# A change to a kernel

A Trainium2 kernel in raw Bass. Each change is traced through the code before it is run; then its result is given, and at the end why.

## The kernel

This version passes the check below.

~~~python
from contextlib import ExitStack
import concourse.bass as bass
from concourse import mybir
F32 = mybir.dt.float32
F32R = mybir.dt.float32r
I32 = mybir.dt.int32
ALU = mybir.AluOpType
ACT = mybir.ActivationFunctionType
P = 128
QUAD = 32
PER = P // QUAD
TILES = 2
BANK = 512
NUM_TABLES = 26
SELECTED = [3, 5, 7, 9, 11, 13, 6]
EXTRA = 4
def runs(features):
    out, i = [], 0
    while i < len(features):
        step = features[i + 1] - features[i] if i + 1 < len(features) else 1
        step = step if step > 0 else 1
        n = 1
        while i + n < len(features) and features[i + n] - features[i + n - 1] == step:
            n += 1
        out.append((i, features[i], step, n))
        i += n
    return out
def dlrm_kernel(nc: bass.Bass, dense, ids, selected_ids, tables, W1, b1, W2, b2, W3, out):
    B, D = dense.shape
    NT = len(tables)
    F = NT + 1
    H1, H2 = W1.shape[1], W2.shape[1]
    PAIRS = F * (F - 1) // 2
    MACRO = TILES * P
    NM = B // MACRO
    KC = next(k for k in range(1, 9) if PAIRS % k == 0 and PAIRS // k <= P)
    KP = PAIRS // KC
    N1, N2 = H1 // P, H2 // P
    GROUPS = MACRO // PER
    first_pair = [f * F - f * (f + 1) // 2 for f in range(F)]
    assert D == P and F <= QUAD and MACRO <= BANK and (N1, N2) == (4, 2)
    NS = len(SELECTED)
    SROWS = tables[SELECTED[0]].shape[0]
    VC = 8
    VK = SROWS // VC
    assert all(tables[f].shape[0] == SROWS for f in SELECTED) and VK * VC == SROWS and VK <= P
    HALF = VC // 2
    ID_PARTS = [range(0, 2), range(2, NS)]
    HOTS = 2
    RAWS = P * QUAD // (VC * D)
    PARTS = ("hi", "lo")
    selected_features = [f + 1 for f in SELECTED]
    gathered_features = [f for f in range(F) if f not in selected_features]
    assert gathered_features[0] == 0
    quads = [gathered_features[i:i + 4] for i in range(0, len(gathered_features), 4)]
    feature_groups = [quads, quads[:-1] + [quads[-1][:2], quads[-1][2:]] if NS % 2 else quads]
    extra_features = selected_features[NS - EXTRA:]
    extra_groups = [extra_features[i:i + 4] for i in range(0, EXTRA, 4)]
    UNIT_BANKS = 2
    PER_BANK = 4
    UNIT = UNIT_BANKS * PER_BANK
    UNITS = P // PER // UNIT
    SW = PER * F
    EARLY = 2
    def is_last(m):
        return isinstance(m, int) and m == NM - 1
    def num_selected(m):
        return NS - EXTRA if is_last(m) else NS
    def groups(m, t):
        return feature_groups[t] + (extra_groups if is_last(m) else [])
    def x_order(m):
        def group(t, g0, g1=None):
            return [("rows", t, g) for g in range(len(groups(m, t)))[g0:g1]]
        def table(*js):
            return [("table", j) for j in js if not is_last(m) and j < num_selected(m + 1)]
        return (group(0, EARLY, 4) + table(0) + group(0, 4) + table(1, 2) + group(1, 0, 4) + table(3)
                + group(1, 4, 5) + table(4) + group(1, 5) + table(5, 6, 7)
                + [("next rows", 0, g) for g in range(EARLY) if not is_last(m)])
    X_USES = len(x_order(0))
    assert X_USES % 2 == 0
    def x_before(m, k, i=None):
        first = NS + EARLY + k - (EXTRA if is_last(m) else 0)
        return m * X_USES + first if i is None else m * (X_USES // 2) + (first + 1 - i) // 2
    def x_use(m, *step):
        if step[:2] == ("rows", 0) and step[2] < EARLY:
            return step[2] - EARLY
        if isinstance(m, int) and m < 0:
            return X_USES - EARLY - NS + step[1]
        return x_order(m).index(step)
    def x_bank_of(m, k):
        return (NS + EARLY + k - (EXTRA if is_last(m) else 0)) % 2
    def x_end(m, t):
        return x_use(m, "rows", t, len(groups(m, t)) - 1) + 1
    assert F % 2 == 1 and 2 * GROUPS == P
    pair_banks = [list(range(f, min(f + 8, F - 1), 2)) for f in range(0, F - 1, 8)]
    Q_CHUNK = len(pair_banks)
    Q_H1 = Q_CHUNK + KC
    Q_H2 = Q_H1 + N1
    Q_Y = Q_H2 + N2
    T_USES = Q_Y + 1
    assert T_USES % 2 == 0
    def tail_at(m, q):
        if is_last(m):
            return q % 4, m * (T_USES // 2) + (q // 4 + 1) if q % 4 < 2 else q // 4
        return q % 2, m * (T_USES // 2) + (q // 2 + 1)
    with ExitStack() as ctx:
        def sb(name, shape, dt=F32):
            return ctx.enter_context(nc.sbuf_tensor(name, shape, dt))
        def ps(name, shape):
            return ctx.enter_context(nc.psum_tensor(name, shape, F32))
        def sem(name):
            return ctx.enter_context(nc.semaphore(name))
        ident = sb("ident", [P, P])
        ids_sb = sb("ids_sb", [P, B // P, NT], I32)
        idx = [sb(f"idx{t}", [P, NT], I32) for t in range(TILES)]
        rows = [sb(f"rows{t}", [P, len(gathered_features), D]) for t in range(TILES)]
        x = [sb(f"x{t}", [D, P, QUAD]) for t in range(TILES)]
        dense_new = sb("dense_new", [D, PER, GROUPS])
        dense_t = [sb(f"dense_t_{part}", [D, PER, GROUPS], F32R) for part in PARTS]
        gram = sb("gram", [P, F, GROUPS])
        pairs = sb("pairs", [GROUPS, PER, PAIRS])
        pairs_t = sb("pairs_t", [KP, 2, KC, MACRO], F32R)
        w1d = [sb(f"w1d_{part}", [P, H1], F32R) for part in PARTS]
        w1p = [sb(f"w1p_{part}", [KP, KC, H1], F32R) for part in PARTS]
        w2 = [sb(f"w2_{part}", [P, N1, H2], F32R) for part in PARTS]
        w3 = sb("w3", [P, N2])
        bias1 = sb("bias1", [P, N1])
        bias2 = sb("bias2", [P, N2])
        h1_new = sb("h1_new", [P, 2, MACRO])
        h1 = sb("h1", [P, 2, N1, MACRO], F32R)
        h2 = sb("h2", [P, N2, MACRO])
        y = sb("y", [GROUPS, NM, PER])
        table_hi = [sb(f"table_hi{j}", [VK, VC, D], F32R) for j in range(NS)]
        table_lo = [sb(f"table_lo{j}", [VK, VC, D], F32R) for j in range(NS)]
        picked = sb("picked", [D, NS, MACRO])
        x_flat = x[1][:].rearrange("d b f -> d (b f)")
        RAW = VC * D
        table_raw = [x_flat[0:VK, i * RAW:(i + 1) * RAW].rearrange("k (c d) -> k c d", c=VC) for i in range(RAWS)]
        w1p_raw = sb("w1p_raw", [KP, KC, H1])
        w2_raw = gram[:].rearrange("p f g -> p (f g)")[:, 0:N1 * H2].rearrange("p (c n) -> p c n", c=N1)
        w1a_raw = h1_new[:].rearrange("p a b -> p (a b)")
        w1b_raw = h2[:].rearrange("p c b -> p (c b)")
        assert N1 * H2 <= F * GROUPS and 2 * MACRO == H1 == N2 * MACRO
        picked_flat = picked[:].rearrange("d j b -> d (j b)")
        extra_at = [(NS - EXTRA) * MACRO + t * EXTRA * D for t in range(TILES)]
        extra_rows = [picked_flat[:, a:a + EXTRA * D].rearrange("p (j d) -> p j d", j=EXTRA) for a in extra_at]
        row_i = sb("row_i", [P, VC], I32)
        row_f = sb("row_f", [P, VC])
        ids_all = sb("ids_all", [P, NS, MACRO], I32)
        hot = [sb(f"hot{i}", [VK, VC, MACRO], F32R) for i in range(HOTS)]
        x_ps = [ps(f"x_ps{i}", [P, 4, P]) for i in range(2)]
        gram_ps = [ps(f"gram_ps{i}", [P, UNIT_BANKS, BANK]) for i in range(2)]
        tail_ps = [ps(f"tail_ps{i}", [P, BANK]) for i in range(2)]
        tail_banks = tail_ps + [b[:].rearrange("p a b -> p (a b)") for b in x_ps]
        ids_loaded = [sem("ids_loaded_first"), sem("ids_loaded_rest")]
        dense_loaded = [sem(f"dense_loaded{t}") for t in range(TILES)]
        weights_loaded = sem("weights_loaded")
        raw_loaded = [sem(f"raw_loaded{i}") for i in range(RAWS)]
        hi_ready = sem("hi_ready")
        lo_ready = sem("lo_ready")
        ids_all_loaded = [sem(f"ids_all_loaded{h}") for h in range(2)]
        iota_ready = sem("iota_ready")
        rows_ready = sem("rows_ready")
        ident_ready = sem("ident_ready")
        pads_ready = sem("pads_ready")
        w_summed = sem("w_summed")
        w_hi_ready = [sem("w_hi_ready_act"), sem("w_hi_ready_dve")]
        w_lo_ready = sem("w_lo_ready")
        idx_ready = sem("idx_ready")
        extra_gathered = [[sem(f"extra_gathered{t}_{g}") for g in range(len(extra_groups))] for t in range(TILES)]
        gathers_begun = sem("gathers_begun")
        gathered = [[sem(f"gathered{t}_{g}") for g in range(len(feature_groups[t]))] for t in range(TILES)]
        hot_ready = sem("hot_ready")
        x_filled = sem("x_filled")
        x_moved = [sem(f"x_moved{i}") for i in range(2)]
        joined = [sem(f"joined{t}") for t in range(TILES)]
        dense_hi_kept = sem("dense_hi_kept")
        dense_kept = sem("dense_kept")
        pairs_hi_moved = sem("pairs_hi_moved")
        h1_moved = sem("h1_moved")
        h1_split = sem("h1_split")
        gram_filled = sem("gram_filled")
        gram_moved = [sem("gram_moved_act"), sem("gram_moved_dve")]
        tail_begun = sem("tail_begun")
        tail_filled = sem("tail_filled")
        tail_moved = [sem(f"tail_moved{i}") for i in range(4)]
        stored = sem("stored")
        def wait_tail_moved(eng, m, q):
            i, n = tail_at(m, q)
            eng.wait_ge(tail_moved[i], n + 1)
        def wait(eng, s, value):
            if not isinstance(value, int) or value > 0:
                eng.wait_ge(s, value)
        block = ctx.enter_context(nc.Block())
        @block.sync
        def _(sp):
            def load_dense(m, t):
                sp.dma_start(rows[t][:, 0, :], dense[bass.ds((m * TILES + t) * P, P), :]).then_inc(dense_loaded[t], 16)
            def load_ids_all(m, h):
                js = slice(ID_PARTS[h][0], ID_PARTS[h][-1] + 1)
                src = selected_ids[js, bass.ds(m * MACRO, MACRO)]
                sp.dma_start(ids_all[:, js, :], src.partition_broadcast(P)).then_inc(ids_all_loaded[h], 16)
            def load_weights():
                sp.dma_start(w1a_raw, W1[0:D, :]).then_inc(weights_loaded, 16)
                sp.dma_start(w1b_raw, W1[D + PAIRS:, :]).then_inc(weights_loaded, 16)
                sp.dma_start(w1p_raw[:],
                             W1[D:D + PAIRS, :].rearrange("(c k) n -> k c n", k=KP)).then_inc(weights_loaded, 16)
                sp.dma_start(w2_raw, W2.rearrange("(c p) n -> p c n", p=P)).then_inc(weights_loaded, 16)
                sp.dma_start(w3[:], W3.rearrange("(c p) o -> p (c o)", p=P),
                             allow_slow_non_contiguous=True).then_inc(weights_loaded, 16)
                sp.dma_start(bias1[:], b1.rearrange("(c p) -> p c", p=P),
                             allow_slow_non_contiguous=True).then_inc(weights_loaded, 16)
                sp.dma_start(bias2[:], b2.rearrange("(c p) -> p c", p=P),
                             allow_slow_non_contiguous=True).then_inc(weights_loaded, 16)
            def load_ids(t0, t1, loaded):
                src = ids[t0 * P:t1 * P, :].rearrange("(t p) f -> p t f", p=P)
                sp.dma_start(ids_sb[:, t0:t1, :], src).then_inc(loaded, 16)
            load_ids(0, TILES, ids_loaded[0])
            load_ids_all(0, 0)
            for j in range(NS):
                if j >= RAWS:
                    sp.wait_ge(hi_ready, j - RAWS + 1)
                    sp.wait_ge(lo_ready, j - RAWS + 1)
                src = tables[SELECTED[j]].rearrange("(k c) d -> k c d", c=VC)
                sp.dma_start(table_raw[j % RAWS], src).then_inc(raw_loaded[j % RAWS], 16)
                if j == 1:
                    load_ids_all(0, 1)
                if j == RAWS - 1:
                    load_ids(TILES, B // P, ids_loaded[1])
                    for t in range(TILES):
                        load_dense(0, t)
                if j == NS - 2:
                    load_weights()
            def next_inputs(m):
                for h in range(2):
                    sp.wait_ge(hot_ready, (m - 1) * (2 * NS) + 2 * (ID_PARTS[h][-1] + 1))
                    load_ids_all(m, h)
                for t in range(TILES):
                    sp.wait_ge(x_filled, x_before(m - 1, x_end(m - 1, t)))
                    load_dense(m, t)
            with sp.Fori(1, NM - 1) as m:
                next_inputs(m)
            next_inputs(NM - 1)
            i, n = tail_at(NM - 1, Q_Y)
            sp.wait_ge(tail_moved[i], n + 1)
            sp.dma_start(out.rearrange("(m g s) o -> g m (s o)", m=NM, s=PER), y[:]).then_inc(stored, 16)
            sp.wait_ge(stored, 16)
        @block.gpsimd
        def _(pool):
            def gather(m, t):
                if isinstance(m, int) and m == 0:
                    pool.wait_ge(ids_loaded[0], 16)
                    ids_t = ids_sb[:, t, :]
                else:
                    pool.wait_ge(idx_ready, (m - 1) * TILES + (t + 1))
                    pool.sem_inc(gathers_begun, 1)
                    ids_t = idx[t]
                for g, features in enumerate(feature_groups[t]):
                    for f in features:
                        if f > 0:
                            gather_table(rows[t][:, gathered_features.index(f), :], f - 1, ids_t, gathered[t][g])
            def gather_table(dst, table, ids_t, done):
                pool.indirect_dma_start(
                    out=dst, out_offset=None, in_=tables[table],
                    in_offset=bass.IndirectOffsetOnAxis(ap=ids_t[:, table:table + 1], axis=0)).then_inc(done, 16)
            def gather_extra(t):
                for g, features in enumerate(extra_groups):
                    for f in features:
                        gather_table(extra_rows[t][:, extra_features.index(f), :], f - 1, idx[t], extra_gathered[t][g])
            pool.iota(row_i[:], pattern=[[1, VC]], base=0, channel_multiplier=VC).then_inc(iota_ready, 1)
            pool.memset(ident[:], 0.0).then_inc(ident_ready, 1)
            pool.wait_ge(ident_ready, 1)
            pool.affine_select(out=ident[:], in_=ident[:], compare_op=ALU.not_equal, fill=1.0, base=0,
                               pattern=[[-1, P]], channel_multiplier=1).then_inc(ident_ready, 1)
            for t in range(TILES):
                gather(0, t)
            with pool.Fori(1, NM - 1) as m:
                for t in range(TILES):
                    gather(m, t)
            gather(NM - 1, 0)
            pool.wait_ge(joined[1], NM - 1)
            pool.sem_inc(gathers_begun, 1)
            gather_extra(0)
            gather(NM - 1, 1)
            gather_extra(1)
        @block.tensor
        def _(pe):
            def x_bank(m, k):
                i = x_bank_of(m, k)
                wait(pe, x_moved[i], x_before(m, k, i))
                return x_ps[i]
            def transposes(m, t, g0, g1):
                for g in range(g0, g1):
                    features = groups(m, t)[g]
                    extra = g - len(feature_groups[t])
                    if extra < 0:
                        pe.wait_ge(gathered[t][g], (m + 1) * 16 * sum(f > 0 for f in features))
                    else:
                        pe.wait_ge(extra_gathered[t][extra], 16 * len(features))
                    if features[0] == 0:
                        pe.wait_ge(dense_loaded[t], (m + 1) * 16)
                    bank = x_bank(m, x_use(m, "rows", t, g))
                    for j, f in enumerate(features):
                        if extra < 0:
                            src = rows[t][:, gathered_features.index(f), :]
                        else:
                            src = extra_rows[t][:, extra_features.index(f), :]
                        last = pe.transpose(bank[:, j, :], src, ident[:])
                    last.then_inc(x_filled, 1)
            def select(m, j):
                if j >= num_selected(m + 1):
                    return
                first = isinstance(m, int) and m < 0
                if first:
                    pe.wait_ge(hi_ready, j + 1)
                bank = x_bank(m, x_use(m, "table", j))[:].rearrange("p a b -> p (a b)")[:, 0:MACRO]
                steps = [(c, part) for c in range(VC) for part in PARTS]
                if first:
                    steps.sort(key=lambda step: step[1])
                for n, (c, part) in enumerate(steps):
                    if c % HALF == 0 and part == "hi":
                        pe.wait_ge(hot_ready, (m + 1) * (2 * NS) + (2 * j + c // HALF + 1))
                    if first and n == VC:
                        pe.wait_ge(lo_ready, j + 1)
                    table = table_hi if part == "hi" else table_lo
                    last = pe.matmul(bank, table[j][:, c, :], hot[j % HOTS][:, c, :],
                                     start=(n == 0), stop=(n == len(steps) - 1))
                last.then_inc(x_filled, 1)
            def gram_products(m, t, u):
                if u == 0:
                    if isinstance(m, int) and m == 0:
                        pe.wait_ge(pads_ready, t + 1)
                    for i in range(2):
                        pe.wait_ge(x_moved[i], x_before(m, x_end(m, t), i))
                    pe.wait_ge(joined[t], m + 1)
                k = t * UNITS + u
                for e in range(2):
                    wait(pe, gram_moved[e], m * (TILES * UNITS) + (k - 1))
                for i in range(UNIT):
                    a = PER * (u * UNIT + i)
                    last = pe.matmul(
                        gram_ps[k % 2][:, i // PER_BANK, (i % PER_BANK) * SW:(i % PER_BANK + 1) * SW],
                        x[t][:, a:a + PER, :], x[t][:, a:a + PER, 0:F], start=True, stop=True)
                last.then_inc(gram_filled, 1)
            def tail_bank(m, q):
                i, n = tail_at(m, q)
                wait(pe, tail_moved[i], n)
                return tail_banks[i]
            def tail_ready(m, q):
                for earlier in range(max(0, q - (4 if is_last(m) else 2)), q):
                    wait_tail_moved(pe, m, earlier)
            def pair_transposes(m, q0, q1):
                if q0 == 0:
                    for e in range(2):
                        pe.wait_ge(gram_moved[e], (m + 1) * (TILES * UNITS))
                for q in range(q0, q1):
                    bank = tail_bank(m, q)
                    for j, f in enumerate(pair_banks[q]):
                        last = pe.transpose(bank[:, j * P:(j + 1) * P],
                                            gram[:, f:f + 2, :].rearrange("p f g -> p (f g)"), ident[:])
                    last.then_inc(tail_filled, 1)
            def chunk_transposes(m, c0, c1):
                for c in range(c0, c1):
                    tail_ready(m, sum(first_pair[fs[0]] < (c + 1) * KP for fs in pair_banks))
                    bank = tail_bank(m, Q_CHUNK + c)
                    pe.sem_inc(tail_begun, 1)
                    for s in range(PER):
                        last = pe.transpose(bank[0:KP, s * GROUPS:(s + 1) * GROUPS],
                                            pairs[:, s, c * KP:(c + 1) * KP], ident[0:GROUPS, 0:GROUPS])
                    last.then_inc(tail_filled, 1)
            def add_product(bank, w, v, start=False, stop=False):
                pe.matmul(bank, w[0], v[0], start=start, stop=False)
                pe.matmul(bank, w[0], v[1], start=False, stop=False)
                return pe.matmul(bank, w[1], v[0], start=False, stop=stop)
            def layer1(m, n):
                bank = tail_bank(m, Q_H1 + n)[:, 0:MACRO]
                cols = slice(n * P, (n + 1) * P)
                pe.wait_ge(dense_kept, m + 1)
                add_product(bank, [w[:, cols] for w in w1d], [v[:].rearrange("p s g -> p (s g)") for v in dense_t],
                            start=True)
                for c in range(KC):
                    wait_tail_moved(pe, m, Q_CHUNK + c)
                    last = add_product(bank, [w[:, c, cols] for w in w1p], [pairs_t[:, i, c, :] for i in range(2)],
                                       stop=(c == KC - 1))
                last.then_inc(tail_filled, 1)
            def layer2(m, n):
                bank = tail_bank(m, Q_H2 + n)[:, 0:MACRO]
                cols = slice(n * P, (n + 1) * P)
                for c in range(N1):
                    pe.wait_ge(h1_split, 1 + m * N1 + (c + 1))
                    last = add_product(bank, [w[:, c, cols] for w in w2], [h1[:, i, c, :] for i in range(2)],
                                       start=(c == 0), stop=(c == N1 - 1))
                last.then_inc(tail_filled, 1)
            def layer3(m):
                tail_ready(m, Q_Y)
                bank = tail_bank(m, Q_Y)
                for s in range(PER):
                    for c in range(N2):
                        last = pe.matmul(bank[0:GROUPS, s:s + 1], h2[:, c, s * GROUPS:(s + 1) * GROUPS],
                                         w3[:, c:c + 1], start=(c == 0), stop=(c == N2 - 1))
                last.then_inc(tail_filled, 1)
            def macro_tile(m, before, ahead):
                transposes(m, 0, EARLY, 3)
                if before:
                    pair_transposes(m - 1, 0, 1)
                transposes(m, 0, 3, 4)
                if before:
                    pair_transposes(m - 1, 1, 2)
                if ahead:
                    select(m, 0)
                if before:
                    pair_transposes(m - 1, 2, Q_CHUNK)
                transposes(m, 0, 4, len(groups(m, 0)))
                if ahead:
                    select(m, 1)
                if before:
                    chunk_transposes(m - 1, 0, 2)
                if ahead:
                    select(m, 2)
                gram_products(m, 0, 0)
                if before:
                    chunk_transposes(m - 1, 2, KC)
                for u in range(1, UNITS):
                    transposes(m, 1, u - 1, u)
                    gram_products(m, 0, u)
                    if before:
                        layer1(m - 1, u - 1)
                transposes(m, 1, 3, 4)
                if ahead:
                    select(m, 3)
                if before:
                    layer1(m - 1, 3)
                transposes(m, 1, 4, 5)
                if ahead:
                    select(m, 4)
                transposes(m, 1, 5, len(feature_groups[1]))
                if before:
                    layer2(m - 1, 0)
                transposes(m, 1, len(feature_groups[1]), len(groups(m, 1)))
                if is_last(m):
                    layer2(m - 1, 1)
                gram_products(m, 1, 0)
                if before and not is_last(m):
                    layer2(m - 1, 1)
                gram_products(m, 1, 1)
                if ahead:
                    select(m, 5)
                if before:
                    layer3(m - 1)
                if ahead:
                    select(m, 6)
                gram_products(m, 1, 2)
                if ahead:
                    select(m, 7)
                if not is_last(m):
                    transposes(m + 1, 0, 0, 1)
                gram_products(m, 1, 3)
                if not is_last(m):
                    transposes(m + 1, 0, 1, EARLY)
            for j in range(NS):
                select(-1, j)
            pe.wait_ge(ident_ready, 2)
            transposes(0, 0, 0, EARLY)
            macro_tile(0, False, True)
            pe.wait_ge(w_lo_ready, 3)
            with pe.Fori(1, NM - 2) as m:
                macro_tile(m, True, True)
            macro_tile(NM - 2, True, True)
            macro_tile(NM - 1, True, False)
            pair_transposes(NM - 1, 0, Q_CHUNK)
            chunk_transposes(NM - 1, 0, KC)
            for n in range(N1):
                layer1(NM - 1, n)
            for n in range(N2):
                layer2(NM - 1, n)
            layer3(NM - 1)
        def gram_quadrants(copy, e, k):
            for s in (2 * e, 2 * e + 1):
                rows_s = slice(QUAD * s, QUAD * (s + 1))
                src = gram_ps[k % 2][rows_s, :, 0:PER_BANK * SW]
                src = src.rearrange("p b (i s f) -> p b i s f", s=PER, f=F)[:, :, :, s, :]
                dst = gram[rows_s, :, k * UNIT:(k + 1) * UNIT]
                last = copy(dst.rearrange("p f (b i) -> p b i f", b=UNIT_BANKS), src)
            return last
        def pair_columns(copy, m, q):
            for j, f0 in enumerate(pair_banks[q]):
                for i in range(2):
                    f = f0 + i
                    block_f = tail_banks[tail_at(m, q)[0]][i * GROUPS:(i + 1) * GROUPS, j * P:(j + 1) * P]
                    n = F - 1 - f
                    last = copy(pairs[:, :, first_pair[f]:first_pair[f] + n],
                                block_f.rearrange("p (s f) -> p s f", f=QUAD)[:, :, f + 1:F])
            return last
        @block.scalar
        def _(act):
            def copy(dst, src):
                return act.activation(dst, src, ACT.Copy)
            def transposes(m, t, g0, g1):
                for g in range(g0, g1):
                    features = groups(m, t)[g]
                    k = x_use(m, "rows", t, g)
                    bank = x_bank_of(m, k)
                    act.wait_ge(x_filled, x_before(m, k + 1))
                    if g == 0:
                        wait(act, dense_kept, m)
                        copy(dense_new[:, :, t * QUAD:(t + 1) * QUAD],
                             x_ps[bank][:, 0, :].rearrange("p (g s) -> p s g", s=PER))
                    for i, f, step, n in runs(features):
                        last = copy(x[t][:, :, f:f + (n - 1) * step + 1:step],
                                    x_ps[bank][:, i:i + n, :].rearrange("p f b -> p b f"))
                    last.then_inc(x_moved[bank], 1)
                    if g == len(feature_groups[t]) - 1 and not is_last(m):
                        index(m + 1, t)
            def index(m, t):
                copy(idx[t][:], ids_sb[:, m * TILES + t, :]).then_inc(idx_ready, 1)
            def select(m, j):
                if j >= num_selected(m + 1):
                    return
                if not (isinstance(m, int) and m < 0):
                    act.wait_ge(joined[1], m + 1)
                k = x_use(m, "table", j)
                bank = x_bank_of(m, k)
                act.wait_ge(x_filled, x_before(m, k + 1))
                src = x_ps[bank][:].rearrange("p a b -> p (a b)")[:, 0:MACRO]
                copy(picked[:, j, :], src).then_inc(x_moved[bank], 1)
            def join(m, t):
                wait(act, gram_filled, (m - 1) * (TILES * UNITS) + (t + 1) * UNITS)
                for i in range(2):
                    act.wait_ge(x_moved[i], x_before(m, -EARLY, i))
                for i, f, step, n in runs(selected_features[:num_selected(m)]):
                    last = copy(x[t][:, :, f:f + (n - 1) * step + 1:step],
                                picked[:, i:i + n, t * P:(t + 1) * P].rearrange("p f b -> p b f"))
                last.then_inc(joined[t], 1)
            def keep_dense(m):
                for t in range(TILES):
                    k = x_use(m, "rows", t, 0)
                    act.wait_ge(x_moved[x_bank_of(m, k)], x_before(m, k + 1, x_bank_of(m, k)))
                copy(dense_t[0][:], dense_new[:]).then_inc(dense_hi_kept, 1)
            def gram_products(m, t, u):
                k = t * UNITS + u
                act.wait_ge(gram_filled, m * (TILES * UNITS) + (k + 1))
                gram_quadrants(copy, 0, k).then_inc(gram_moved[0], 1)
            def pair_transposes(m, q):
                act.wait_ge(tail_filled, m * T_USES + (q + 1))
                pair_columns(copy, m, q).then_inc(tail_moved[tail_at(m, q)[0]], 1)
            def chunk_transposes(m, c0, c1):
                for c in range(c0, c1):
                    q = Q_CHUNK + c
                    act.wait_ge(tail_filled, m * T_USES + (q + 1))
                    copy(pairs_t[:, 0, c, :], tail_banks[tail_at(m, q)[0]][0:KP, 0:MACRO]).then_inc(pairs_hi_moved, 1)
            def layer1(m, n):
                q = Q_H1 + n
                act.wait_ge(tail_filled, m * T_USES + (q + 1))
                act.wait_ge(h1_split, m * N1 + n)
                bank = tail_at(m, q)[0]
                src = tail_banks[bank][:, 0:MACRO]
                act.activation(h1_new[:, n % 2, :], src, ACT.Relu, bias=bias1[:, n:n + 1]).then_inc(h1_moved, 1)
                act.activation(h1[:, 0, n, :], src, ACT.Relu, bias=bias1[:, n:n + 1]).then_inc(tail_moved[bank], 1)
            def layer2(m, n):
                q = Q_H2 + n
                act.wait_ge(tail_filled, m * T_USES + (q + 1))
                bank = tail_at(m, q)[0]
                act.activation(h2[:, n, :], tail_banks[bank][:, 0:MACRO], ACT.Relu,
                               bias=bias2[:, n:n + 1]).then_inc(tail_moved[bank], 1)
            def layer3(m):
                act.wait_ge(tail_filled, m * T_USES + (Q_Y + 1))
                bank = tail_at(m, Q_Y)[0]
                copy(y[:, m, :], tail_banks[bank][0:GROUPS, 0:PER]).then_inc(tail_moved[bank], 1)
            def macro_tile(m, before, ahead):
                transposes(m, 0, EARLY, 3)
                if before:
                    pair_transposes(m - 1, 0)
                transposes(m, 0, 3, 4)
                if not before:
                    act.wait_ge(lo_ready, NS)
                join(m, 1)
                if ahead:
                    select(m, 0)
                if before:
                    pair_transposes(m - 1, 2)
                transposes(m, 0, 4, len(groups(m, 0)))
                if ahead:
                    select(m, 1)
                if before:
                    chunk_transposes(m - 1, 0, 2)
                if ahead:
                    select(m, 2)
                if not before:
                    act.wait_ge(w_lo_ready, 1)
                gram_products(m, 0, 0)
                if before:
                    chunk_transposes(m - 1, 2, KC)
                for u in range(1, UNITS):
                    transposes(m, 1, u - 1, u)
                    gram_products(m, 0, u)
                    if before:
                        layer1(m - 1, u - 1)
                transposes(m, 1, 3, 4)
                if ahead:
                    select(m, 3)
                if before:
                    layer1(m - 1, 3)
                else:
                    copy(w1p[0][:], w1p_raw[:]).then_inc(w_hi_ready[0], 1)
                transposes(m, 1, 4, 5)
                if ahead:
                    select(m, 4)
                transposes(m, 1, 5, len(feature_groups[1]))
                if before:
                    layer2(m - 1, 0)
                transposes(m, 1, len(feature_groups[1]), len(groups(m, 1)))
                if is_last(m):
                    layer2(m - 1, 1)
                gram_products(m, 1, 0)
                keep_dense(m)
                if before and not is_last(m):
                    layer2(m - 1, 1)
                gram_products(m, 1, 1)
                if ahead:
                    select(m, 5)
                if before:
                    layer3(m - 1)
                if ahead:
                    select(m, 6)
                gram_products(m, 1, 2)
                if ahead:
                    select(m, 7)
                    join(m + 1, 0)
                if not is_last(m):
                    transposes(m + 1, 0, 0, 1)
                gram_products(m, 1, 3)
                if not is_last(m):
                    transposes(m + 1, 0, 1, EARLY)
            act.nop().then_inc(tail_moved[0], 1)
            for j in range(NS):
                act.wait_ge(raw_loaded[j % RAWS], 16 * (j // RAWS + 1))
                copy(table_hi[j][:], table_raw[j % RAWS]).then_inc(hi_ready, 1)
                if j > 0:
                    select(-1, j - 1)
            act.wait_ge(weights_loaded, 16 * 7)
            copy(w2[0][:], w2_raw).then_inc(w_hi_ready[0], 1)
            select(-1, NS - 1)
            act.wait_ge(ids_loaded[1], 16)
            join(0, 0)
            transposes(0, 0, 0, EARLY)
            macro_tile(0, False, True)
            act.wait_ge(w_lo_ready, 3)
            with act.Fori(1, NM - 2) as m:
                macro_tile(m, True, True)
            macro_tile(NM - 2, True, True)
            macro_tile(NM - 1, True, False)
            for q in range(0, Q_CHUNK, 2):
                pair_transposes(NM - 1, q)
            chunk_transposes(NM - 1, 0, KC)
            for n in range(N1):
                layer1(NM - 1, n)
            for n in range(N2):
                layer2(NM - 1, n)
            layer3(NM - 1)
        @block.vector
        def _(dve):
            def copy(dst, src):
                return dve.tensor_copy(dst, src)
            def low_part(lo, whole, hi):
                return dve.tensor_tensor(lo, whole, hi.bitcast(F32), ALU.subtract)
            def selected(m, j):
                if isinstance(m, int) and m == 0:
                    return j + 1
                return x_before(m - 1, x_use(m - 1, "table", j) + 1)
            def build_hot(m, j, c0=0, c1=VC):
                if j >= num_selected(m):
                    return
                if c0 == 0:
                    dve.wait_ge(ids_all_loaded[0 if j in ID_PARTS[0] else 1], (m + 1) * 16)
                    if j >= HOTS:
                        dve.wait_ge(x_filled, selected(m, j - HOTS))
                    elif not (isinstance(m, int) and m == 0):
                        dve.wait_ge(x_filled, selected(m - 1, NS - 1 - (NS - 1 - j) % HOTS))
                for c in range(c0, c1):
                    last = dve.tensor_scalar(hot[j % HOTS][:, c, :], ids_all[0:VK, j, :],
                                             row_f[0:VK, c:c + 1], None, ALU.is_equal)
                    if c % HALF == HALF - 1:
                        last.then_inc(hot_ready, 1)
            def keep_dense(m):
                dve.wait_ge(dense_hi_kept, m + 1)
                low_part(dense_t[1][:], dense_new[:], dense_t[0][:]).then_inc(dense_kept, 1)
            def gram_products(m, k):
                dve.wait_ge(gram_filled, m * (TILES * UNITS) + (k + 1))
                gram_quadrants(copy, 1, k).then_inc(gram_moved[1], 1)
            def pair_transposes(m, q):
                dve.wait_ge(tail_filled, m * T_USES + (q + 1))
                pair_columns(copy, m, q).then_inc(tail_moved[tail_at(m, q)[0]], 1)
            def chunk_transposes(m, c0, c1):
                for c in range(c0, c1):
                    q = Q_CHUNK + c
                    dve.wait_ge(pairs_hi_moved, m * KC + (c + 1))
                    bank = tail_at(m, q)[0]
                    low_part(pairs_t[:, 1, c, :], tail_banks[bank][0:KP, 0:MACRO],
                             pairs_t[:, 0, c, :]).then_inc(tail_moved[bank], 1)
            def layer1(m, n):
                dve.wait_ge(h1_moved, m * N1 + (n + 1))
                wait_tail_moved(dve, m, Q_H1 + n)
                low_part(h1[:, 1, n, :], h1_new[:, n % 2, :], h1[:, 0, n, :]).then_inc(h1_split, 1)
            def macro_tile(m, before, ahead):
                hots = build_hot if ahead else lambda *a: None
                hots(m + 1, 0, 0, HALF)
                if before:
                    gram_products(m - 1, TILES * UNITS - 1)
                hots(m + 1, 0, HALF, VC)
                hots(m + 1, 1, 0, HALF)
                if before:
                    pair_transposes(m - 1, 1)
                hots(m + 1, 1, HALF, VC)
                if before:
                    pair_transposes(m - 1, 3)
                hots(m + 1, 2)
                if before:
                    chunk_transposes(m - 1, 0, 2)
                else:
                    split_layer2()
                gram_products(m, 0)
                if before:
                    chunk_transposes(m - 1, 2, KC)
                gram_products(m, 1)
                if before:
                    layer1(m - 1, 0)
                hots(m + 1, 3, 0, HALF)
                gram_products(m, 2)
                if before:
                    layer1(m - 1, 1)
                hots(m + 1, 3, HALF, VC)
                gram_products(m, 3)
                if before:
                    layer1(m - 1, 2)
                hots(m + 1, 4)
                if before:
                    layer1(m - 1, 3)
                else:
                    split_layer1()
                hots(m + 1, 5, 0, HALF)
                gram_products(m, UNITS)
                keep_dense(m)
                hots(m + 1, 5, HALF, VC)
                gram_products(m, UNITS + 1)
                hots(m + 1, 6)
                hots(m + 1, 7)
                gram_products(m, UNITS + 2)
            def split_layer2():
                dve.wait_ge(w_hi_ready[0], 1)
                low_part(w2[1][:], w2_raw, w2[0][:]).then_inc(w_lo_ready, 1)
                dve.wait_ge(w_lo_ready, 1)
            def split_layer1():
                dve.wait_ge(lo_ready, NS)
                dve.memset(x[1][:, :, F:QUAD], 0.0).then_inc(pads_ready, 1)
                dve.tensor_tensor(w1a_raw, w1a_raw, w1b_raw, ALU.add).then_inc(w_summed, 1)
                dve.wait_ge(w_summed, 1)
                copy(w1d[0][:], w1a_raw).then_inc(w_hi_ready[1], 1)
                dve.wait_ge(w_hi_ready[0], 2)
                low_part(w1p[1][:], w1p_raw[:], w1p[0][:]).then_inc(w_lo_ready, 1)
                dve.wait_ge(w_hi_ready[1], 1)
                low_part(w1d[1][:], w1a_raw, w1d[0][:]).then_inc(w_lo_ready, 1)
            dve.nop().then_inc(tail_moved[1], 1)
            dve.nop().then_inc(h1_split, 1)
            dve.memset(x[0][:, :, F:QUAD], 0.0).then_inc(pads_ready, 1)
            dve.wait_ge(iota_ready, 1)
            copy(row_f[:], row_i[:]).then_inc(rows_ready, 1)
            dve.wait_ge(rows_ready, 1)
            def split_table(j):
                dve.wait_ge(hi_ready, j + 1)
                low_part(table_lo[j][:], table_raw[j % RAWS], table_hi[j][:]).then_inc(lo_ready, 1)
            for j in range(HOTS):
                build_hot(0, j)
            for j in range(HOTS):
                split_table(j)
            for j in range(HOTS, NS):
                build_hot(0, j)
                split_table(j)
            macro_tile(0, False, True)
            with dve.Fori(1, NM - 2) as m:
                macro_tile(m, True, True)
            macro_tile(NM - 2, True, True)
            macro_tile(NM - 1, True, False)
            gram_products(NM - 1, TILES * UNITS - 1)
            for q in range(1, Q_CHUNK, 2):
                pair_transposes(NM - 1, q)
            chunk_transposes(NM - 1, 0, KC)
            for n in range(N1):
                layer1(NM - 1, n)
_INS = (["r_dense_features", "ids"] + [f"tbl_{f}" for f in range(NUM_TABLES)]
        + ["W_top1", "b_top1", "W_top2", "b_top2", "W_top3"])
def kernel(**inputs):
    import numpy as _np
    import concourse.bacc as _bacc
    from concourse import mybir as _mybir
    from concourse.bass_utils import run_bass_kernel_spmd as _run
    nc = _bacc.Bacc("TRN2", target_bir_lowering=False, num_devices=1)
    given = {name: _np.ascontiguousarray(inputs[name]) for name in _INS}
    given["selected_ids"] = _np.ascontiguousarray(given["ids"].T[SELECTED])
    arrays, aps = {}, {}
    for name, a in given.items():
        arrays[f"in_{name}_dram"] = a
        aps[name] = nc.dram_tensor(f"in_{name}_dram", a.shape, _mybir.dt.from_np(a.dtype), kind="ExternalInput").ap()
    batch = inputs["r_dense_features"].shape[0]
    out = nc.dram_tensor("out_0_dram", (batch, 1), _mybir.dt.float32, kind="ExternalOutput").ap()
    dlrm_kernel(nc, aps["r_dense_features"], aps["ids"], aps["selected_ids"],
                [aps[f"tbl_{f}"] for f in range(NUM_TABLES)],
                aps["W_top1"], aps["b_top1"], aps["W_top2"], aps["b_top2"], aps["W_top3"], out)
    r = _run(nc, [arrays], core_ids=[0])
    return r.results[0]["out_0_dram"]
~~~

## The check

Each version is built for the chip and then run in the instruction-level simulator with its race detector on. The run must end, and the outputs must be finite and agree with the reference within bounds. A version can fail by a data race, a semaphore race, a deadlock, NaN or inf, wrong values, a read of memory that it has not written, or a refusal by the build. The simulator fills memory that was never written with NaN and refuses most reads of bytes that still belong to an earlier tile.

## Change 1, to the kernel above

~~~diff
--- before.py
+++ after.py
@@ -13,7 +13,7 @@
 BANK = 512
 NUM_TABLES = 26
 SELECTED = [3, 5, 7, 9, 11, 13, 6]
-EXTRA = 4
+EXTRA = 3
 def runs(features):
     out, i = [], 0
     while i < len(features):
@@ -47,6 +47,7 @@
     HALF = VC // 2
     ID_PARTS = [range(0, 2), range(2, NS)]
     HOTS = 2
+    HELP = 2
     RAWS = P * QUAD // (VC * D)
     PARTS = ("hi", "lo")
     selected_features = [f + 1 for f in SELECTED]
@@ -145,6 +146,8 @@
         extra_at = [(NS - EXTRA) * MACRO + t * EXTRA * D for t in range(TILES)]
         extra_rows = [picked_flat[:, a:a + EXTRA * D].rearrange("p (j d) -> p j d", j=EXTRA) for a in extra_at]
         row_i = sb("row_i", [P, VC], I32)
+        row_neg = sb("row_neg", [P, VC])
+        distance = sb("distance", [VK, HELP, MACRO])
         row_f = sb("row_f", [P, VC])
         ids_all = sb("ids_all", [P, NS, MACRO], I32)
         hot = [sb(f"hot{i}", [VK, VC, MACRO], F32R) for i in range(HOTS)]
@@ -171,6 +174,9 @@
         gathers_begun = sem("gathers_begun")
         gathered = [[sem(f"gathered{t}_{g}") for g in range(len(feature_groups[t]))] for t in range(TILES)]
         hot_ready = sem("hot_ready")
+        hot_helped = sem("hot_helped")
+        row_neg_ready = sem("row_neg_ready")
+        distance_ready = sem("distance_ready")
         x_filled = sem("x_filled")
         x_moved = [sem(f"x_moved{i}") for i in range(2)]
         joined = [sem(f"joined{t}") for t in range(TILES)]
@@ -234,6 +240,7 @@
             def next_inputs(m):
                 for h in range(2):
                     sp.wait_ge(hot_ready, (m - 1) * (2 * NS) + 2 * (ID_PARTS[h][-1] + 1))
+                    sp.wait_ge(hot_helped, ID_PARTS[h][-1] + 1)
                     load_ids_all(m, h)
                 for t in range(TILES):
                     sp.wait_ge(x_filled, x_before(m - 1, x_end(m - 1, t)))
@@ -320,6 +327,8 @@
                 for n, (c, part) in enumerate(steps):
                     if c % HALF == 0 and part == "hi":
                         pe.wait_ge(hot_ready, (m + 1) * (2 * NS) + (2 * j + c // HALF + 1))
+                    if first and n == VC - HELP:
+                        pe.wait_ge(hot_helped, j + 1)
                     if first and n == VC:
                         pe.wait_ge(lo_ready, j + 1)
                     table = table_hi if part == "hi" else table_lo
@@ -631,10 +640,27 @@
                 gram_products(m, 1, 3)
                 if not is_last(m):
                     transposes(m + 1, 0, 1, EARLY)
+            def help_hot(j):
+                act.wait_ge(ids_all_loaded[0 if j in ID_PARTS[0] else 1], 16)
+                if j > 0:
+                    act.wait_ge(hot_helped, j)
+                if j >= HOTS:
+                    act.wait_ge(x_filled, j - HOTS + 1)
+                for i in range(HELP):
+                    c = VC - HELP + i
+                    last = act.activation(distance[:, i, :], ids_all[0:VK, j, :], ACT.Abs, bias=row_neg[0:VK, c:c + 1])
+                last.then_inc(distance_ready, 1)
+                act.wait_ge(distance_ready, j + 1)
+                act.activation(hot[j % HOTS][:, VC - HELP:, :], distance[:], ACT.Relu, bias=1.0,
+                               scale=-1.0).then_inc(hot_helped, 1)
             act.nop().then_inc(tail_moved[0], 1)
+            act.wait_ge(iota_ready, 1)
+            act.activation(row_neg[:], row_i[:], ACT.Copy, scale=-1.0).then_inc(row_neg_ready, 1)
+            act.wait_ge(row_neg_ready, 1)
             for j in range(NS):
                 act.wait_ge(raw_loaded[j % RAWS], 16 * (j // RAWS + 1))
                 copy(table_hi[j][:], table_raw[j % RAWS]).then_inc(hi_ready, 1)
+                help_hot(j)
                 if j > 0:
                     select(-1, j - 1)
             act.wait_ge(weights_loaded, 16 * 7)
@@ -676,10 +702,11 @@
                         dve.wait_ge(x_filled, selected(m, j - HOTS))
                     elif not (isinstance(m, int) and m == 0):
                         dve.wait_ge(x_filled, selected(m - 1, NS - 1 - (NS - 1 - j) % HOTS))
-                for c in range(c0, c1):
+                helped = HELP if isinstance(m, int) and m == 0 else 0
+                for c in range(c0, min(c1, VC - helped)):
                     last = dve.tensor_scalar(hot[j % HOTS][:, c, :], ids_all[0:VK, j, :],
                                              row_f[0:VK, c:c + 1], None, ALU.is_equal)
-                    if c % HALF == HALF - 1:
+                    if c in (HALF - 1, VC - 1 - helped):
                         last.then_inc(hot_ready, 1)
             def keep_dense(m):
                 dve.wait_ge(dense_hi_kept, m + 1)
~~~

### Trace

1. The diff, in order.
 - `EXTRA` goes from 4 to 3, which alters `num_selected`, `extra_groups`, `x_before`, `x_bank_of`, `extra_at` and `extra_rows`.
 - `HELP = 2` is new.
 - `row_neg` [128,8] fp32 and `distance` [VK,2,256] fp32 are new in SBUF.
 - Semaphores `hot_helped`, `row_neg_ready` and `distance_ready` are new.
 - SP adds a wait on `hot_helped` in `next_inputs`.
 - PE adds a wait on `hot_helped` in the first selects.
 - ScalarE gains `help_hot` and the `row_neg` activation.
 - VectorE builds only chunks 0 to 5 for macro-tile 0 and moves an increment.

2. Shapes under `EXTRA` = 3. F = 27 and NS = 7, so 20 features are gathered in five quads; tile 1 has six groups because NS is odd. `extra_features` = [12, 14, 7], one group of three. `extra_at` = 4*256 + t*384 = 1024 and 1408, ending at 1792 = 7*256. The rows therefore fill exactly `picked` columns 4 to 6.

3. Does an odd EXTRA break the alternation of `x_ps`? X_USES = 2+1+1+2+4+1+1+1+1+2+2 = 18, still even. Macro-tile NM-2 now has 15 uses, with tables 0 to 3 only. Its last two, "next rows", have indices 13 and 14, absolute base (NM-2)*18 + 9 + 13 = (NM-1)*18 + 4. From the other side, `x_before(NM-1, -2)` = (NM-1)*18 + 7+2-2-3 = +4. They agree, and `x_bank_of` gives 4 % 2 = 0, the same parity. The per-bank form gives (4+1-i)//2 = 2 and 2, which is four uses split evenly. For k = 0 it gives 6 uses, three per bank. PE and ScalarE both take the bank from this function, so the shift by one is carried consistently.

4. Do the three gathered tables overwrite `picked` too early? Pool waits `joined[1], NM - 1`, which is reached by `join(NM-2, 1)`, the last reader of columns 4 to 6. `join(NM-2, 0)` precedes it on ScalarE's strict FIFO. Afterwards `select(NM-2, 0..3)` writes columns 0 to 3 and `join(NM-1, t)` reads `picked[:, 0:4]`. The regions are disjoint. PE waits `extra_gathered` for 16*3 = 48, and three DMAs supply it. Closed.

5. Table 3 is now selected in NM-2. VectorE calls `hots(m + 1, 3, ...)` with 3 < 4, so it builds both halves. `hot_ready` reaches (NM-1)*14 + 8, which is what PE's last select asks. PE and ScalarE both have `select(m, 3)` after `transposes(m, 1, 3, 4)`. For slot reuse, j = 3 waits on `selected(m, 1)`, the earlier user of `hot[1]`. No cycle arises.

6. Increments of `hot_ready` with helping. For macro-tile 0, `range(0, min(8, 6))` runs c = 0 to 5 and the increment falls at c = 3 and c = 5: two per table. Later tiles have helped = 0 and increment at 3 and 7. `macro_tile(0)` passes m + 1 = 1, so it is not helped. Every threshold of 2*NS per tile stays right.

7. PE's first selects. Steps are sorted so hi chunks 0 to 7 come first. Waits: n = 0 for `hot_ready` 2j+1; n = 4 for 2j+2; n = 6 for `hot_helped` j+1; n = 8 for `lo_ready`. Chunks 6 and 7 are read first at n = 6 and 7, after the new wait. The lo pass rereads them later. Each chunk has a writer before its read.

8. Reuse of `hot` by ScalarE. At j = 2, `help_hot` waits `x_filled` >= 1, the end of `select(-1, 0)` on the same slot; at j = 6 it waits 5, the end of `select(-1, 4)`. VectorE's `build_hot(1, 0)` waits `selected(0, 6)` = 7 before overwriting chunks 6 and 7 of slot 0; PE had waited `hot_helped` 7 by then, so ScalarE's write is ordered through PE. Slot 1 waits for 6, with j = 5 the last user. VectorE and ScalarE write different chunks at the same time. Closed.

9. `distance`. Two Abs activations write it and the second increments `distance_ready`; the Relu waits j+1. The Trainium skill's PSUM page calls the ScalarE queue strict FIFO, so the second completing covers the first. The next j waits `hot_helped` >= j before rewriting, which covers the Relu's read. `row_neg` waits `iota_ready`, and its own increment is awaited before use.

10. `ids_all`. `help_hot` waits the half's load: 16 on index 0 for j = 0, 1 and on index 1 otherwise. SP reloads half 0 after `hot_helped` >= 2 and half 1 after 7; the Abs reads precede those increments through `distance_ready`. The total is exactly 7, so the constant threshold inside the loop is met in every trip.

11. Is there a deadlock in the prologue? ScalarE at j = 0 copies `table_hi0`, helps 0 and goes on. At j = 1 it helps 1, then `select(-1, 0)` waits for PE, which needs `hot_ready` 2, `hot_helped` 1 and `lo_ready` 1. VectorE builds 0 and 1 and then splits 0 when `hi_ready` is 1. At j = 2 the `x_filled` >= 1 wait is already met by that select. At j = 4, SP needs `hi_ready` 1 and `lo_ready` 1 before loading. At j = 6 the wait for 5 was met in the previous iteration. The second half of `ids_all` is issued at SP's j = 1, ahead of any gated load. No cycle.

12. Values. `row_i` = 8p + c, `row_neg` its negative. |id - row| is an exact small integer in fp32, and Relu(1 - d) is 1 at a match and 0 elsewhere. This equals `is_equal`. The ScalarE page gives func(scale*in + bias) and lists Abs and Relu as filler in every table set. That a Copy multiplies by its scale fits the page's statement that multiplying by a constant runs there.

13. Operand legality. Int32 input on ScalarE appears in `index`; F32R output appears in `table_hi`. The bias `row_neg[0:VK, c:c+1]` is [VK,1] fp32. `bias=1.0` is an immediate on a Relu; the page allows immediate scale and bias, though how the builder materialises 1.0 is not printed. Output and input are both [VK,2,256].

14. Space per partition, in bytes. `ident` to `x`: 512+208+20480+32768 = 53968. `dense_new` to `pairs_t`: 1024+2048+6912+5616+6144 = 21744. Weights, biases and `w1p_raw`: 4096+12288+8192+32+6144 = 30752. `h1_new`, `h1`, `h2`: 12288. Tables 57344, `picked` 7168, `ids_all` 7168, `hot` 16384, `row_i` and `row_f` 64. Sum 206880; new 2080 gives 208960. `ids_sb` and `y` add 112 per 128 rows of batch. At B = 4096 that is 3584, total 212544 against about 212,800 (about 208 KiB). It fits narrowly; B itself is not printed, and B = 8192 would not have fitted before the change.

15. Weighing. The bank parity shift of step 3 and the reuse of `hot` in step 8 both close. What remains is the thin space margin at a large batch and the float bias. The riskiest new access is ScalarE's write of `hot[j % HOTS][:, VC - HELP:, :]`, closed by `act.wait_ge(x_filled, j - HOTS + 1)` and PE's `pe.wait_ge(hot_helped, j + 1)`. The forecast is a pass.

Verdict before the run: it passes the check (chance of passing: 82 in 100).

### Result

The version passed the check.

## Why change 1 passed

A near version failed with a data race:

~~~text
RaceCondition: Single-core race (core 0)
WRITE(ids_all) without proper synchronization with prior op READ(ids_all) which is Activation instruction #28, but this WRITE is only synchronized with Activation instructions through #26. The current op is SDMA packets on HWDGE queue of SP (qSPDynamicHW) engines 0,1,2,3,4,5,6,7,8,9,10,11,12,13,14,15 (#21 on engine 0).
Prior Instruction I-2454 : ACT Activation out=[dt.float32@distance_set+256:[[512, 125], [1, 256]]] in=[dt.int32@ids_all_set+1280:[[1792, 125], [1, 256]], dt.float32@row_neg_set+7:[[8, 125], [1, 1]], 1, 0] func=ActivationFunctionType.Abs  update:S[distance_ready]++1
[cut]
~~~

From that version to this one:

~~~diff
--- before.py
+++ after.py
@@ -241,4 +241,5 @@
                 for h in range(2):
                     sp.wait_ge(hot_ready, (m - 1) * (2 * NS) + 2 * (ID_PARTS[h][-1] + 1))
+                    sp.wait_ge(hot_helped, ID_PARTS[h][-1] + 1)
                     load_ids_all(m, h)
                 for t in range(TILES):
~~~

The place where the near version breaks is the reload of `ids_all`. In the kernel before the change only VectorE's `tensor_scalar` reads that buffer, so SP's `hot_ready` wait before `load_ids_all(m, h)` covers every reader. The change adds a second reader, `help_hot` on ScalarE, and the `hot_ready` count of 14 that SP awaits before the second half's first reload does not cover its Abs reads of tables 5 and 6. The added `sp.wait_ge(hot_helped, ID_PARTS[h][-1] + 1)` covers them, with thresholds 2 and 7. Each `hot_helped` increment is the Relu, issued after `act.wait_ge(distance_ready, j + 1)`, hence after both Abs reads of table j.

The near version lacks only that line. Its message names offset 1280 = 5*256 of `ids_all` and column 7 of `row_neg`: the second Abs of table 5, overwritten by an SP load. Table 5 lies in `range(2, NS)`, so this is the second half's reload, behind `hot_ready` >= 14. Before building table 6, VectorE runs `split_table(5)`, which waits `hi_ready` 6. That orders ScalarE only through the copy into `table_hi[5]`. The copy stands two activations before that Abs, as #26 stands before #28; that #26 is this copy is inferred.

The deciding rule comes from code and message: a reload must wait on signals that together cover the reads of every reader of the buffer on another engine than the one that issues the reload.

On a chip. No chip run of this version is shown, and a pass in the simulator leaves that open.

The trace in hindsight. The forecast was right. Step 10 decided it: it found the ScalarE reads of `ids_all` and closed them with `hot_helped` >= 2 and 7, the waits that the near version lacks; the race shown there is on the second half, where the threshold is 7. The recounts agree: 18 and 15 uses in step 3, `extra_at` 1024 and 1408, and 208960 bytes before `ids_sb` and `y` in step 14. Step 15 called the write of `hot` riskiest; the near version failed at the `ids_all` reload. The pass settles for the check that the space suffices at its batch size, which is not printed, and that the builder takes `bias=1.0`, which step 13 left open. A larger batch is not run.

To carry over. When a change moves part of a computation to another engine, list each input buffer that the new engine now reads and check that what the DMA reloading it waits on covers that engine's reads as complete, as well as the old reader's.
